# A change to a kernel

A Trainium2 kernel in raw Bass. Each change is traced through the code before it is run; then its result is given, and at the end why.

## The inputs

From the reference program:

~~~python
kernel_name = 'mk_gnn_resnorm_d2_gnn_r8_540b69'
~~~

The reference program's inputs, by name, type and shape:

~~~text
x: float32 [12500, 32]
src: int32 [212500]
dst: int32 [212500]
edge_attr_32: float32 [212500, 32]
edge_attr_4: float32 [212500, 4]
L1_gnn_W1: float32 [32, 64]
L1_gnn_b1: float32 [64]
L1_gnn_W2: float32 [64, 256]
L1_gnn_b2: float32 [256]
L1_gnn_si_w0: float32 [8, 8]
L1_gnn_si_w1: float32 [8, 8]
~~~

## The kernel

This version passes the check below. Parts that the changes do not touch are left out, as marked.

~~~python
import math
from contextlib import ExitStack
import concourse.bass as bass
from concourse import mybir
F32 = mybir.dt.float32
BF16 = mybir.dt.bfloat16
F16 = mybir.dt.float16
I32 = mybir.dt.int32
ALU = mybir.AluOpType
ACT = mybir.ActivationFunctionType
AX_X = mybir.AxisListType.X
RMAX = bass.bass_isa.ReduceOp.max
P = 128
TPG = 4
GPC = 4
TPC = TPG * GPC
SPC = 2
TPS = TPC // SPC
SW = 76
TWIN = 11
UT = 11
QUARTERS = 4
QUARTER = TPC // QUARTERS
UPP = 8
DVE_TILES = (5,)
CPP = 5
UW = 104
# ... lines 28 to 30 left out
HB = 14
KR = 5
OHS = P + 2
LR = 15
GB = 14
SLACK = 40
WIDE = 512
D = 32
MUL = 8
HID = 64
WN = 4 * MUL * MUL
DM = 8 * MUL
ALPHA = 0.25
C110 = 1.0 / 3.0 ** 0.5
SI_SCALE = 1.0 / MUL ** 0.5
EPS = 1e-5
def gnn_program(nc, x_d, src_d, dst_d, first_d, efT_d, sh_d, w1_d, b1_d, w2_d, si_d, out_d):
    n_out = out_d.shape[0]
    NPAD = x_d.shape[0]
    NP = NPAD // P
    CHUNKS = src_d.shape[0]
    TILES = CHUNKS * TPC
# ... lines 53 to 55 left out
    NC = P
    SKIPS = -(-NP * D // WIDE)
    PAIRS = CHUNKS // 2
    PT = CPP * TPC + UPP * UT
    PATTERNS = -(-TILES // PT)
    U = PATTERNS * UPP
    DT = U * UT
    CG = (TILES - DT) // TPC
    LAST = TILES - UPP * UT
    REGULAR = (PATTERNS - 1) * PT
    RW = HR * TWIN
    LW = -(-RANGES * RW // 4) * 4
    RISE = n_out / CHUNKS
    NG = NP // GB
    HBS = NP // HB
    SPLITS = 2
# ... lines 72 to 75 left out
    assert NP % HB == 0 and (RANGES - 1) * HR < NP <= RANGES * HR and RW <= WIDE and CHUNKS % 4 == 0 and NP % GB == 0
    assert CG * TPC + DT == TILES and CG % 2 == 1 and UT * TWIN <= P and DT % TPC == 0 and NP * TWIN <= 2048
    def dve_evicts(i):
        return len(DVE_TILES) * (i // UT) + sum(t < i % UT for t in DVE_TILES)
    def act_evicts(i):
        return i - dve_evicts(i)
    def chunk_tile(n):
# ... lines 83 to 90 stand in the diff
        return [n for n in range(CG) if chunk_turn(n) == u]
    def last_chunk_of(g):
        return CHUNKS - 1 if g == NG - 1 else min(CHUNKS - 1, math.ceil((GB * P * (g + 1) + SLACK) / RISE) - 1)
    def turn_of(g):
        tiles = TPC * (last_chunk_of(g) + 1)
        unit = max(u for u in range(U) if unit_tile(u) < tiles)
        chunk = max(n for n in range(CG) if chunk_tile(n) < tiles)
# ... lines 98 to 109 left out
    def tile_of(slot):
        return slot // 2 + slot % 2 * TPS
    def slot_of(tile):
        return tile % TPS * 2 + tile // TPS
    def counted_tiles(row):
        return (row[:, 0:REGULAR].rearrange("p (n q) -> p n q", q=PT)[:, :, CPP * TPC:PT], row[:, LAST:TILES])
    def counted_places(t):
        return t[:, 0:DT - UPP * UT].rearrange("p (n q) -> p n q", q=UPP * UT), t[:, DT - UPP * UT:DT]
    ctx = ExitStack()
    with ctx:
        def sb(name, shape, dt=F32):
            return ctx.enter_context(nc.sbuf_tensor(name, shape, dt))
        def sem(name):
            return ctx.enter_context(nc.semaphore(name))
        y_d = nc.dram_tensor("scaled_x_table", (NPAD, D), F32).ap()
        x1_d = nc.dram_tensor("x1_table", (NPAD, D), F32).ap()
# ... lines 126 to 135 left out
        var = sb("var", [P, NP])
# ... lines 137 to 143 left out
        rel_tile = room[0][:, NC * D:NC * D + TILES // 2].bitcast(BF16)
# ... lines 145 to 150 left out
        lane = sb("lane", [P, NC, TPC], BF16)
# ... lines 152 to 156 left out
        lo2 = prod_all[0:CHUNKS, 1].rearrange("p t c i o -> p (t c i o)")[:, 896:896 + TPC * TWIN // 2].bitcast(BF16)
        count2 = prod_all[0:CHUNKS, 1].rearrange("p t c i o -> p (t c i o)")[:, 1024:1024 + TPC * TWIN // 2].bitcast(BF16)
        lane_i = sb("lane_i", [P, WIDE], I32)
        lane_f = sb("lane_f", [P, WIDE])
        ident = sb("ident", [P, P])
# ... lines 162 to 165 left out
        w1 = sb("w1", [P, GPC, HID])
        b1 = sb("b1", [2 * HID, 1])
        w2t = sb("w2t", [P, 2, 4, MUL, MUL])
        b2p = sb("b2p", [P, 2, WN], BF16)
        ones_b = sb("ones_b", [P, P], BF16)
        si = sb("si", [P, P])
        span = sb("span", [P, 4])
        spans = sb("spans", [P, 4])
        near_f = sb("near_f", [P, 6])
        near = sb("near", [P, 1], I32)
# ... lines 176 to 184 stand in the diff
        def staged(at, shape):
            size = 1
            for d in shape:
                size *= d
            names = "abc"[:len(shape)]
            return stage[:, at:at + size].rearrange(f"p ({' '.join(names)}) -> p {' '.join(names)}",
                                                    **dict(zip(names, shape)))
# ... lines 192 to 196 left out
        w2 = hT[0][:].rearrange("p (v f) -> p v f", v=2)
        b2t = hT[1][:, 0:WN].rearrange("p (c o i) -> p c o i", c=4, o=MUL)
        b2h = hT[1][:, WN:WN + WN // 2].bitcast(BF16)
# ... lines 200 to 203 left out
        key = sb("key", [P, DT])
        low = sb("low", [P, DT])
        dst_c = key
        high = oh_all[0][:].rearrange("p t w -> p (t w)")[:, 0:DT]
# ... lines 208 to 215 left out
        dsrc = flat[:, 0:DT].bitcast(I32)
# ... lines 217 to 221 left out
        tile_at_i = z_row[0:U].rearrange("p g f -> p (g f)")[:, 2 * P:2 * P + UT].bitcast(I32)
        tile_at = z_row[0:U].rearrange("p g f -> p (g f)")[:, 2 * P + 32:2 * P + 32 + UT]
        unit_rise = z_sq[:].rearrange("p g f -> p (g f)")[:, 3 * P - 32:3 * P - 32 + U]
        blocks = q_sb[:, 0:NP, :]
        picked = flat1[:, 0:HB * D].rearrange("p (h f) -> p h f", f=D)
        part_rows = flat1[:, 512:512 + HBS * D].rearrange("p (j f) -> p j f", f=D)
        ohhigh = flat1[:, 768:768 + NP]
# ... lines 229 to 234 stand in the diff
        ps_w = [ps[:, 2 * b:2 * b + 2, :].rearrange("p a (t n) -> p (a t) n", t=2) for b in range(2)]
        ps_h2 = ps[:, 4, :]
        ps_bank = [[ps[:, 2 * b + m, :] for m in range(2)] for b in range(2)]
        ps_pair = ps[:, 6, 0:SPC * SW].rearrange("p (s w) -> p s w", s=SPC)
# ... lines 239 to 250 left out
        ps_deg = ps[:, 7, 0:NP]
# ... lines 252 to 254 left out
        s_win = sem("s_win")
        s_pool_c = sem("s_pool_c")
# ... lines 257 to 265 left out
        s_ndoh = sem("s_ndoh")
        s_ndmm = sem("s_ndmm")
        s_doh = sem("s_doh")
        s_dmm = sem("s_dmm")
        s_degree = sem("s_degree")
# ... lines 271 to 277 stand in the diff
        s_src = sem("s_src")
        s_key = sem("s_key")
        s_member = sem("s_member")
# ... lines 281 to 303 left out
        s_pace = sem("s_pace")
# ... lines 305 to 309 left out
        s_edge = [sem(f"s_edge{k}") for k in range(2)]
        s_g = [[sem(f"s_g{l}_{k}") for k in range(2)] for l in range(2)]
        s_oh = [sem(f"s_oh{l}") for l in range(2)]
        s_sum = [sem(f"s_sum{l}") for l in range(2)]
# ... lines 314 to 330 left out
        s_b2 = sem("s_b2")
# ... lines 332 to 334 left out
        s_scal = sem("s_scal")
        s_ft = sem("s_ft")
# ... lines 337 to 348 left out
        def _(sp):
            sp.dma_start(dst_i[:], dst_d).then_inc(s_in, 16)
            sp.dma_start(first_tile_i, dst_d[0:1, :].to_broadcast([P, TILES])).then_inc(s_in, 16)
            sp.dma_start(first_i[:], first_d.to_broadcast([P, GROUPS])).then_inc(s_in, 16)
            sp.dma_start(tile_i, dst_d[0:1, :].rearrange("o (n t) -> (o n) t", t=TPC)).then_inc(s_in, 16)
            first_row = counted_tiles(dst_d[0:1, :])
            sp.dma_start(tile_at_i[0:U - UPP], first_row[0].rearrange("o n (v t) -> (o n) v t", t=UT)).then_inc(s_din, 16)
            sp.dma_start(tile_at_i[U - UPP:U], first_row[1].rearrange("o (v t) -> (o v) t", t=UT)).then_inc(s_din, 16)
            sp.dma_start(unit_first[:, 0:U - UPP].rearrange("o (n v) -> o n v", v=UPP),
                         first_row[0][:, :, 0::UT],
# ... lines 359 to 377 stand in the diff
            for m in range(HPC):
                sp.dma_start(w1[:, 2 * m:2 * m + 2, :], w1_d[:, m::HPC, :]).then_inc(s_win, 16)
# ... lines 380 to 401 stand in the diff
                sp.dma_start(y_v[:, c, :], blocks[:, c, :]).then_inc(s_table[0], 16)
            def load_edges(n):
# ... lines 404 to 424 stand in the diff
            for g in range(NG):
                sp.wait_ge(s_row[1], g + 1)
                a, b = g * GB, min((g + 1) * GB, full)
                if b > a:
                    sp.dma_start(out_d[a * P:b * P, :].rearrange("(h l) f -> l h f", l=P),
                                 q_sb[:, a:b, :]).then_inc(s_out, 16)
                    sent += 1
                if a <= full < (g + 1) * GB and rest:
                    sp.dma_start(out_d[full * P:n_out, :], q_sb[0:rest, full, :]).then_inc(s_out, 16)
                    sent += 1
            sp.wait_ge(s_out, 16 * sent)
        @block.gpsimd
        def _(pool):
            pool.iota(lane_i[:], [[1, WIDE]], base=0, channel_multiplier=0).then_inc(s_pool_c, 1)
            pool.memset(bounds[:, 0:1], 1.0 - TWIN).then_inc(s_bounds, 1)
            pool.memset(bounds[:, 1:2], 1.0 - SW).then_inc(s_bounds, 1)
            pool.memset(ident[:], 0.0).then_inc(s_pool_c, 1)
            pool.wait_ge(s_pool_c, 2)
# ... lines 443 to 453 left out
            pool.memset(places[:], 0.0).then_inc(s_pool_c, 1)
            def place(made, cols, base, pattern):
                pool.wait_ge(s_pool_c, made)
                pool.affine_select(out=places[:, cols], in_=places[:, cols], compare_op=ALU.not_equal, fill=1.0, base=base,
                                   pattern=pattern, channel_multiplier=1).then_inc(s_pool_c, 1)
# ... lines 459 to 462 left out
            pool.wait_ge(s_pool_c, 15)
            pool.memset(node_at, float(2 * WIDE)).then_inc(s_member, 1)
# ... lines 465 to 467 left out
            for v, (cols, base, pattern) in enumerate(((slice(0, MUL), 3 * MUL, [[-1, MUL]]),
                                                       (slice(0, MUL), 4 * MUL, [[-1, MUL]]),
                                                       (slice(MUL, D), 0, [[-1, MUL], [-MUL, 3]]),
                                                       (slice(MUL, D), 5 * MUL, [[-1, MUL], [-MUL, 3]]))):
                if v:
# ... lines 473 to 510 stand in the diff
                act.activation(sumT[layer], zero_b[0:sumT[layer].shape[0], 0:1].to_broadcast([sumT[layer].shape[0], SUMW]),
                               ACT.Copy).then_inc(s_zero, 1)
            act.wait_ge(s_bounds, 2)
            for v, places_of in enumerate((rel_tile, rel_b[:])):
# ... lines 515 to 521 left out
            act.wait_ge(s_pool_c, 15)
# ... lines 523 to 527 left out
            act.wait_ge(s_scaled, SPLITS)
            act.activation(table[:, :, 0:D], blocks, ACT.Copy).then_inc(s_high_part, 1)
# ... lines 530 to 549 left out
            def deviations(layer, g):
                cut = slice(g * GB, (g + 1) * GB)
# ... lines 552 to 607 left out
        def _(pe):
            ohhi_v = ohhi[:, 0:NP * TPC].rearrange("p (c t) -> p c t", t=TPC)
            ohlo_v = ohlo[:, 0:NC * TPC].rearrange("p (c t) -> p c t", t=TPC)
            ohhi_w = ohhi[:, 2048:2048 + NP * TPC].rearrange("p (c t) -> p c t", t=TPC)
            ohlo_w = ohlo[:, 2048:2048 + NC * TPC].rearrange("p (c t) -> p c t", t=TPC)
            pe.wait_ge(s_pool_c, 15)
            for n in range(CHUNKS):
                if n % 4 == 0:
                    pe.wait_ge(s_toh, n // 4 + 1)
                mm = pe.matmul(ps_count, ones_at[:, CHUNKS - n:2 * CHUNKS - n],
                               oht[:, n // 4 % 4, n % 4].rearrange("p w t -> p (w t)"),
                               start=(n == 0), stop=(n == CHUNKS - 1))
                if n % 4 == 3:
                    mm.then_inc(s_tmm, 1)
            pe.wait_ge(s_near, 1)
            all_near = pe.value_load(near[0:1, 0:1], min_val=0, max_val=1)
# ... lines 624 to 633 stand in the diff
                    for k, (a, b) in enumerate(((ohhi_v, ohlo_v), (ohhi_w, ohlo_w))):
                        pe.wait_ge(s_doh, 4 * i + 2 * k + 6)
                        for t in range(TPC):
                            mm = pe.matmul(ps_deg, b[:, :, t], a[:, :, t], start=False, stop=False)
                        mm.then_inc(s_dmm, 1)
            pe.matmul(ps_deg, zero_b[:], zero_b[:, 0:NP], start=False, stop=True).then_inc(s_degree, 1)
            pe.wait_ge(s_maxdeg, 1)
            pe.wait_ge(s_tile_at, 2)
            pe.transpose(ps_pos, node_at, ident[0:U, 0:U]).then_inc(s_tile_at, 1)
            chunks_in, units_in, groups_out = [0], [0], [0]
            def wait_sums_bank():
                if chunks_in[0]:
                    pe.wait_ge(s_acc[0], SPC * chunks_in[0])
# ... lines 647 to 650 left out
            def window_sums(n):
# ... lines 652 to 656 left out
                for t in range(TPC):
                    mm = pe.matmul(ps_sum[0][:, t // TPS, :], xg[k][:, t, :], oh[0][k][:, t, :],
                                   start=(t % TPS == 0), stop=(t % TPS == TPS - 1))
                mm.then_inc(s_sum[0], 1)
            def message_sums(n, tiles=range(TPS)):
# ... lines 662 to 667 left out
                for t in tiles:
                    mm = pe.matmul(ps_pair, msg[k][:, SPC * t:SPC * (t + 1), :].rearrange("p s f -> p (s f)"), oh[1][k][:, t::TPS, :],
# ... lines 670 to 672 left out
            def wide_sums(layer, rows, n, landed):
                HALVES = TPC // 2
                with pe.Fori(0, WIDES) as v:
# ... lines 676 to 679 left out
                    for m in range(HALVES):
                        pe.wait_ge(s_woh[layer], n * (WIDES * HALVES) + v * HALVES + m + 1)
                        for t in range(2):
                            row = 2 * m + t if layer == 0 else slot_of(2 * m + t)
                            mm = pe.matmul(ps_wide[layer], rows[:, row, :], wide_oh[layer][:, t, :],
# ... lines 685 to 763 left out
            with pe.Else():
                pe.wait_ge(s_key, 7)
                pe.wait_ge(s_pos, 1)
                for b in range(7):
                    for c in range(WIDE // P):
                        mm = pe.matmul(ps[:, b, c * P:(c + 1) * P], zero_b[:], zero_b[:], start=True, stop=True)
# ... lines 770 to 792 left out
            pe.wait_ge(s_row[0], NG)
            for q in range(SKIPS):
                if q >= 1:
                    pe.wait_ge(s_xtc, q)
                for b, (c, w) in enumerate(skip_pieces(q)):
                    mm = pe.transpose(ps_xt[0:w, b * P:(b + 1) * P], x_flat[:, c:c + w], ident[:])
                mm.then_inc(s_xt, 1)
# ... lines 800 to 802 left out
                for b, (c, w) in enumerate(skip_pieces(q)):
                    mm = pe.matmul(ps_si[:, b * P:b * P + w], x1T[q % 2][0:w, b * P:(b + 1) * P], si[0:w, 0:w],
                                   start=True, stop=True)
                mm.then_inc(s_si, 1)
            pe.wait_ge(s_sic, SKIPS)
            def hidden_pair(n, k, m, edges, first):
                if m == 0:
# ... lines 810 to 816 stand in the diff
                    pe.wait_ge(s_prod, 2 * (GPC * n + j - 1))
                for v in range(2):
                    pe.matmul(ps_bank[j % 2][v], ones_b[:],
                              b2p[:].rearrange("p h f -> p (h f)"), start=True, stop=False)
                pe.wait_ge(s_relu, HPC * n + j // 2 + 1)
                for v in range(2):
                    t = j % 2 * 2 + v
                    mm = pe.matmul(ps_bank[j % 2][v], hT[j // 2][:, t * P:(t + 1) * P],
                                   w2t[:].rearrange("p h c o i -> p (h c o i)"), start=False, stop=True)
                mm.then_inc(s_w, 1)
# ... lines 827 to 861 left out
        def _(dve):
# ... lines 863 to 876 left out
            def tile_one_hots(i):
                if i >= 4:
                    dve.wait_ge(s_tmm, i - 3)
                dve.tensor_tensor(oht[:, i % 4],
                                  rel_tile[:, 4 * TPC * i:4 * TPC * (i + 1)].rearrange("p (n t) -> p n t", t=TPC).unsqueeze(
                                      2).to_broadcast([P, 4, TWIN, TPC]),
                                  lane[:, 0:TWIN, :].unsqueeze(1).to_broadcast([P, 4, TWIN, TPC]),
                                  ALU.is_equal).then_inc(s_toh, 1)
# ... lines 885 to 901 left out
            for v in range(2):
                dve.tensor_tensor(rise_of[v], rows_of[v][..., UT - 1::UT], rows_of[v][..., 0::UT],
                                  ALU.subtract).then_inc(s_dve_c, 1)
# ... lines 905 to 907 left out
            step(dve.tensor_scalar(near_f[:, 4:5], near_f[:, 4:5], UW - TWIN + 0.5, None, ALU.is_le))
            step(dve.tensor_tensor(near_f[:, 3:4], near_f[:, 3:4], near_f[:, 4:5], ALU.mult))
            dve.wait_ge(s_member, 1)
            dve.wait_ge(s_din, 64)
            dve.tensor_tensor(tile_at, tile_at_i, tile_at_i[:, 0:1].to_broadcast([U, UT]), ALU.subtract).then_inc(s_tile_at, 1)
            dve.wait_ge(s_tile_at, 1)
# ... lines 914 to 926 stand in the diff
                return t[:, 2048 * k:2048 * (k + 1)].rearrange("p (c t) -> p c t", t=TPC)
            def degree_one_hots(i, k, n):
                cols = slice(n * TPC, n * TPC + TPC) if isinstance(n, int) else bass.ds(n * TPC, TPC)
                for v, m, oht in ((hi, NP, ohhi), (lo, NC, ohlo)):
                    dve.tensor_tensor(halves(oht, k)[:, 0:m, :], v[:, cols].unsqueeze(1).to_broadcast([P, m, TPC]),
                                      lane[:, 0:m, :], ALU.is_equal).then_inc(s_doh, 1)
            with dve.If(all_near == 1):
                dve.tensor_tensor(node_f.rearrange("p (w t) -> p w t", w=TWIN),
                                  tile_i.unsqueeze(1).to_broadcast([CHUNKS, TWIN, TPC]),
                                  lane_f[0:CHUNKS, 0:TWIN].unsqueeze(2).to_broadcast([CHUNKS, TWIN, TPC]),
                                  ALU.add).then_inc(s_ndoh, 1)
                dve.wait_ge(s_ndoh, 1)
                dve.tensor_copy(node_i, node_f).then_inc(s_ndoh, 1)
                dve.wait_ge(s_ndoh, 2)
                dve.tensor_scalar(part2_i, node_i, 7, None, ALU.logical_shift_right).then_inc(s_ndoh, 1)
                dve.wait_ge(s_ndoh, 3)
                dve.tensor_copy(hi2, part2_i).then_inc(s_ndoh, 1)
                dve.wait_ge(s_ndoh, 4)
                dve.tensor_scalar(part2_i, node_i, P - 1, None, ALU.bitwise_and).then_inc(s_ndoh, 1)
                dve.wait_ge(s_ndoh, 5)
                dve.tensor_copy(lo2, part2_i).then_inc(s_ndoh, 1)
# ... lines 948 to 963 stand in the diff
            with dve.Else():
                dve.wait_ge(s_toh, CHUNKS // 4)
                dve.tensor_scalar(part_i, dst_i[:], 7, None, ALU.logical_shift_right).then_inc(s_doh, 1)
# ... lines 967 to 969 left out
                dve.tensor_scalar(part_i, dst_i[:], P - 1, None, ALU.bitwise_and).then_inc(s_doh, 1)
# ... lines 971 to 973 left out
                for k in range(2):
                    degree_one_hots(0, k, k)
                with dve.Fori(1, PAIRS) as i:
# ... lines 977 to 982 stand in the diff
            step(dve.tensor_scalar(mean[:], deg[:], 1.0, None, ALU.min))
            dve.wait_ge(s_root, 1)
            step(dve.reciprocal(deg[:], root[:]))
            step(dve.tensor_tensor(dinv[:], deg[:], mean[:], ALU.mult))
            dve.wait_ge(s_xin, 16)
            for q in range(SPLITS):
# ... lines 989 to 1035 stand in the diff
                return t[:, bass.ds(first, count)]
            def one_hots(layer, n):
                k = n % 2
                if n >= 2:
                    dve.wait_ge(s_sum[layer], n - 1)
                a = chunk_tile(n) if layer == 0 else n * TPC
                spans_of = near_lanes[:, 0:SW] if layer == 0 else ps_mlane
                dve.tensor_tensor(oh[layer][k], rel_b[:, a:a + TPC].unsqueeze(2).to_broadcast([P, TPC, SW]),
                                  spans_of.unsqueeze(1).to_broadcast([P, TPC, SW]),
                                  ALU.is_equal).then_inc(s_oh[layer], 1)
            def load_bases(tile):
                at = tile // TPG
                _, found = nc.values_load_multi_w_load_instructions(
# ... lines 1049 to 1051 left out
            def add_sums(n, bases):
                dve.wait_ge(s_sum[1], n + 1)
                if n:
                    dve.wait_ge(s_acc[1], SPC * n)
                for v in range(SPC):
                    at = bass.ds(bases[v], SW)
                    part = slice(v * DM, (v + 1) * DM)
                    dve.tensor_tensor(sumT_all[part, at], sumT_all[part, at], ps_pair[part, v, :],
                                      ALU.add).then_inc(s_acc[1], 1)
            def add_wide_sums(layer, n, reduced=None, of=None):
                HALVES = TPC // 2
                dsts, first = (dst_f, n * TPC) if of is None else of
# ... lines 1064 to 1068 left out
                with dve.Fori(0, WIDES) as v:
# ... lines 1070 to 1080 left out
                    at = bass.ds(v * WIDE, WIDE)
# ... lines 1082 to 1177 left out
            def add_unit(u):
# ... lines 1179 to 1182 left out
                at = bass.ds(bases[u % 4], UW)
                dve.tensor_tensor(sumT_all[0:D3, at], sumT_all[0:D3, at], ps_unit, ALU.add).then_inc(s_dacc, 1)
                dense_adds[0] += 1
            def add_gathered(n, bases):
                dve.wait_ge(s_sum[0], n + 1)
                for v in range(SPC):
                    wait_adds()
                    at = bass.ds(bases[v], SW)
# ... lines 1191 to 1195 left out
            def add_picked_rows(m, t):
# ... lines 1197 to 1205 left out
                for j in range(HBS):
# ... lines 1207 to 1213 left out
                    dve.tensor_reduce(part_rows[:, j, :], picked.rearrange("p h f -> p f h"), AX_X,
                                      ALU.add).then_inc(s_pick, 1)
                dve.wait_ge(s_pick, tile * (2 * HBS) + 2 * HBS)
                dve.tensor_reduce(xg[0][:, bass.ds(t, 1), :].rearrange("p t f -> p (t f)"),
                                  part_rows.rearrange("p j f -> p f j"), AX_X, ALU.add).then_inc(s_xrow, 1)
            for layer in range(2):
                dve.sem_inc(s_wmm[layer], 1)
            dve.wait_ge(s_key, 7)
            dve.wait_ge(s_pos, 1)
            with dve.If(all_near == 1):
                for u in range(U + 2):
                    for t in range(UT):
# ... lines 1226 to 1228 left out
                        if 0 <= made < DT and made % UT in DVE_TILES:
                            evict(made // UT, made % UT)
                        if u == 0 and t == 3:
                            clear_pads(0)
                            rest_of_high_part()
                        if u == 0 and t == 4:
                            one_hots(0, 0)
                            one_hots(0, 1)
                        if u == 0 and t == 6:
                            low_part()
# ... lines 1239 to 1244 stand in the diff
                        if t == 4 and u >= 1:
                            for n in chunks_of(u - 1):
                                if n + 2 < CG:
# ... lines 1248 to 1252 left out
                        if t == 8 and 1 <= u <= U:
                            place_of(u - 1)
                        if t == 9 and u in groups_at:
                            g = groups_at[u]
                            fetch_rows(0, g, z_row[:])
# ... lines 1258 to 1263 stand in the diff
                dve.wait_ge(s_ohs, 1)
                dve.sem_inc(s_xrow, 1)
                dve.wait_ge(s_zero, 1)
                dve.sem_inc(s_var[0], NG - 1)
                dve.wait_ge(s_evict, act_evicts(DT))
                dve.tensor_copy(dst_f, dst_i[:]).then_inc(s_far, 1)
                for to, of in zip(counted_places(dst_c), counted_tiles(dst_i)):
                    dve.tensor_copy(to, of).then_inc(s_far, 1)
# ... lines 1272 to 1303 left out
            def products(n, k, j, first):
# ... lines 1305 to 1309 left out
                cut = slice(TPG * j, TPG * (j + 1))
# ... lines 1311 to 1397 left out
    w1, b1 = np.asarray(inputs["L1_gnn_W1"]), np.asarray(inputs["L1_gnn_b1"])
    w2, b2 = np.asarray(inputs["L1_gnn_W2"]), np.asarray(inputs["L1_gnn_b2"])
# ... lines 1400 to 1404 left out
    rows = -(-(n + 1) // P) * P
    def padded(a, count, value=0):
# ... lines 1407 to 1414 left out
    for to, of in enumerate((0, 1, 3, 2)):
# ... lines 1416 to 1442 left out
~~~

## The check

Each version is built for the chip and then run in the instruction-level simulator with its race detector on. The run must end, and the outputs must be finite and agree with the reference within bounds. A version can fail by a data race, a semaphore race, a deadlock, NaN or inf, wrong values, a read of memory that it has not written, or a refusal by the build. The simulator fills memory that was never written with NaN and refuses most reads of bytes that still belong to an earlier tile.

## Change 1, to the kernel above

~~~diff
--- before.py
+++ after.py
@@ -83,8 +83,13 @@
         return n // CPP * PT + n % CPP * TPC
     def unit_tile(u):
         return (u // UPP * PT + CPP * TPC if u < U - UPP else LAST) + u % UPP * UT
-    SRC_LOADS = sum(1 + (unit_tile(n * UPP) % TPC != 0) + ((unit_tile(n * UPP) + UPP * UT) % TPC != 0)
-                    for n in range(PATTERNS))
+    def loads_of(first, count):
+        return 1 + (first % TPC != 0) + ((first + count) % TPC != 0)
+    def gathered_in(n):
+        return min(CPP, CG - n * CPP) * TPC
+    SRC_LOADS = sum(loads_of(unit_tile(n * UPP), UPP * UT) for n in range(PATTERNS))
+    IDX_LOADS = sum(loads_of(n * PT, gathered_in(n)) for n in range(PATTERNS))
+    assert CG == sum(gathered_in(n) for n in range(PATTERNS)) // TPC
     def chunk_turn(n):
         return U * (n + 1) // CG
     def chunks_of(u):
@@ -176,9 +181,12 @@
         idx = [sb(f"idx{k}", [P, TPC], I32) for k in range(2)]
         xg = [sb(f"xg{k}", [P, TPC, D]) for k in range(2)]
         sh = [sb(f"sh{k}", [P, TPC, 4]) for k in range(2)]
-        efT = [sb(f"efT{k}", [P, TPG * P]) for k in range(2)]
+        efT_all = sb("efT_all", [P, 2, TPG * P])
+        efT = [efT_all[:, k] for k in range(2)]
+        idx0 = efT_all[:].rearrange("p k e -> p (k e)")[:, 0:CG * TPC].bitcast(I32)
         oh_all = [sb(f"oh{k}", [P, TPC, SW]) for k in range(2)]
         oh = [[o[:] for o in oh_all]] * 2
+        idx0_block = oh_all[1][:].rearrange("p t w -> p (t w)")[:, 0:CG * TPC].bitcast(I32)
         stage = sb("stage", [P, NP * D3 // 2])
         hi, lo = (stage[:, v * TILES // 2:(v + 1) * TILES // 2].bitcast(BF16) for v in range(2))
         table = stage[:].bitcast(BF16).rearrange("p (h f) -> p h f", f=D3)
@@ -229,6 +237,8 @@
         ohlowT = flat1[:, 896:896 + P // 2].bitcast(BF16)
         ohhi = z_sb[:, 0:64, :].rearrange("p c f -> p (c f)").bitcast(BF16)
         ohlo = q_sb[:, 0:64, :].rearrange("p c f -> p (c f)").bitcast(BF16)
+        LX = NC + TWIN - 1
+        lox = ohlo[0:CHUNKS, 0:TPC * LX].rearrange("p (t j) -> p t j", j=LX)
         oht = z_sb[:, 64:128, :].rearrange("p c f -> p (c f)").bitcast(BF16)[:, 0:16 * TPC * TWIN].rearrange(
             "p (b n w t) -> p b n w t", b=4, w=TWIN, t=TPC)
         ps = ctx.enter_context(nc.psum_tensor("ps", [P, 8, 512], F32))
@@ -271,7 +281,9 @@
         s_root = sem("s_root")
         s_w2x = sem("s_w2x")
         s_table = [sem("s_y_table"), sem("s_x1_table")]
-        s_idx = [[sem(f"s_idx{l}_{k}") for k in range(2)] for l in range(2)]
+        s_idx = [sem(f"s_idx{k}") for k in range(2)]
+        s_own = sem("s_own")
+        s_remap = sem("s_remap")
         s_begun = [sem(f"s_begun{l}") for l in range(2)]
         s_scaled = sem("s_scaled")
         s_din = sem("s_din")
@@ -359,19 +371,21 @@
                          allow_slow_non_contiguous=True).then_inc(s_din, 16)
             sp.dma_start(unit_first[:, U - UPP:U], first_row[1][:, 0::UT],
                          allow_slow_non_contiguous=True).then_inc(s_din, 16)
+            def load_sources(to, first, count, landed):
+                head, tail = -first % TPC, (first + count) % TPC
+                if head:
+                    sp.dma_start(to[:, 0:head], src_d[first // TPC][:, TPC - head:TPC]).then_inc(landed, 16)
+                c, full = (first + head) // TPC, (count - head - tail) // TPC
+                sp.dma_start(to[:, head:head + full * TPC].rearrange("p (n t) -> p n t", t=TPC),
+                             src_d[c:c + full].rearrange("n p t -> p n t")).then_inc(landed, 16)
+                if tail:
+                    sp.dma_start(to[:, count - tail:count], src_d[c + full][:, 0:tail]).then_inc(landed, 16)
             for n in range(PATTERNS):
-                to = dsrc[:, n * UPP * UT:(n + 1) * UPP * UT]
-                a = unit_tile(n * UPP)
-                head = -a % TPC
-                if head:
-                    sp.dma_start(to[:, 0:head], src_d[a // TPC][:, TPC - head:TPC]).then_inc(s_src, 16)
-                c, full = (a + head) // TPC, (UPP * UT - head) // TPC
-                sp.dma_start(to[:, head:head + full * TPC].rearrange("p (n t) -> p n t", t=TPC),
-                             src_d[c:c + full].rearrange("n p t -> p n t")).then_inc(s_src, 16)
-                tail = UPP * UT - head - full * TPC
-                if tail:
-                    sp.dma_start(to[:, head + full * TPC:UPP * UT], src_d[c + full][:, 0:tail]).then_inc(s_src, 16)
+                load_sources(dsrc[:, n * UPP * UT:(n + 1) * UPP * UT], unit_tile(n * UPP), UPP * UT, s_src)
             sp.dma_start(x_sb[:], x_d.rearrange("(h l) f -> l h f", l=P)).then_inc(s_xin, 16)
+            for n in range(PATTERNS):
+                a = n * CPP * TPC
+                load_sources(idx0[:, a:a + gathered_in(n)], n * PT, gathered_in(n), s_own)
             for b in range(2):
                 sp.dma_start(w2[b * HID:(b + 1) * HID, 0, :], w2_d[0:HID, :]).then_inc(s_win, 16)
             sp.dma_start(w2[:, 1, :], w2_d[HID:HID + 1, :].to_broadcast([P, WN])).then_inc(s_win, 16)
@@ -380,22 +394,14 @@
             for b in range(2):
                 sp.dma_start(b1[b * HID:(b + 1) * HID, :], b1_d).then_inc(s_win, 16)
             sp.dma_start(si[:], si_d).then_inc(s_win, 16)
-            def load_indices(layer, n):
+            def load_indices(n):
                 k = n % 2
                 if n >= 2:
-                    sp.wait_ge(s_g[layer][k], 16 * TPC * (n // 2))
-                elif layer == 1:
-                    sp.wait_ge(s_g[0][k], 16 * TPC * ((CG + 1 - k) // 2))
-                if layer == 0:
-                    for v in range(SPC):
-                        a = chunk_tile(n) + v * TPS
-                        sp.dma_start(idx[k][:, v * TPS:(v + 1) * TPS],
-                                     src_d[a // TPC][:, a % TPC:a % TPC + TPS]).then_inc(s_idx[0][k], 16)
-                else:
-                    sp.dma_start(idx[k][:], src_d[n]).then_inc(s_idx[1][k], 16)
+                    sp.wait_ge(s_g[1][k], 16 * TPC * (n // 2))
+                sp.dma_start(idx[k][:], src_d[n]).then_inc(s_idx[k], 16)
             for n in range(2):
-                load_indices(0, n)
-            y_v = y_d.rearrange("(h l) f -> l h f", l=P)
+                load_indices(n)
+            y_v = y_d.rearrange("(l h) f -> l h f", l=P)
             for q in range(SPLITS):
                 sp.wait_ge(s_scaled, q + 1)
                 c = slice(q * SC, (q + 1) * SC)
@@ -404,21 +410,20 @@
                 k = n % 2
                 if n >= 2:
                     sp.wait_ge(s_msg, 2 * (n - 1))
-                sp.dma_start(efT[k][:], efT_d[n]).then_inc(s_edge[k], 16)
+                sp.dma_start(efT[k], efT_d[n]).then_inc(s_edge[k], 16)
                 sp.dma_start(sh[k][:], sh_d[n]).then_inc(s_edge[k], 16)
-            for n in range(2, CG):
-                load_indices(0, n)
+            for k in range(2):
+                sp.wait_ge(s_g[0][k], 16 * TPC * ((CG + 1 - k) // 2))
             for n in range(2):
                 load_edges(n)
-                load_indices(1, n)
             x1_v = x1_d.rearrange("(h l) f -> l h f", l=P)
             for g in range(NG):
                 sp.wait_ge(s_row[0], g + 1)
                 sp.dma_start(blocks_of(x1_v, g), blocks_of(x_sb, g)).then_inc(s_table[1], 16)
-            load_indices(1, 2)
+            load_indices(2)
             for n in range(2, CHUNKS):
                 if n + 1 < CHUNKS:
-                    load_indices(1, n + 1)
+                    load_indices(n + 1)
                 load_edges(n)
             full, rest = n_out // P, n_out % P
             sent = 0
@@ -473,38 +478,39 @@
                     pool.wait_ge(s_places, v)
                 pool.affine_select(out=places[:, cols], in_=places[:, cols], compare_op=ALU.not_equal, fill=1.0,
                                    base=-DM - base, pattern=pattern, channel_multiplier=1).then_inc(s_places, 1)
-            def gather(layer, k, i, rows, table):
-                loads = SPC if layer == 0 else 1
-                pool.wait_ge(s_idx[layer][k], 16 * loads * i + 16 * loads)
-                if not isinstance(i, int) or i:
-                    if layer == 0:
-                        pool.wait_ge(s_sum[0], 2 * i + k - 1)
-                    else:
-                        pool.wait_ge(s_ft, 2 * (2 * i + k - 1))
-                        pool.wait_ge(s_scal, 2 * (2 * i + k - 1))
-                elif layer == 0:
-                    pool.wait_ge(s_table[0], 16 * SPLITS)
-                else:
-                    pool.wait_ge(s_sum[0], CG)
-                    pool.wait_ge(s_table[1], 16 * NG)
-                pool.sem_inc(s_begun[layer], 1)
+            pool.wait_ge(s_remap, 2)
+            pool.tensor_scalar(idx0, idx0, NP, None, ALU.mult).then_inc(s_remap, 1)
+            pool.wait_ge(s_remap, 3)
+            pool.tensor_tensor(idx0, idx0, idx0_block, ALU.add).then_inc(s_remap, 1)
+            def gather_rows(to, table, at, landed):
+                pool.indirect_dma_start(to, None, table, bass.IndirectOffsetOnAxis(ap=at, axis=0)).then_inc(landed, 16)
+            pool.wait_ge(s_remap, 4)
+            pool.wait_ge(s_table[0], 16 * SPLITS)
+            for n in range(CG):
+                if n >= 2:
+                    pool.wait_ge(s_sum[0], n - 1)
+                pool.sem_inc(s_begun[0], 1)
                 for t in range(TPC):
-                    if layer == 0 and t % QUARTER == 0 and (not isinstance(i, int) or i):
-                        pool.wait_ge(s_pace, QUARTERS * (2 * i + k - 2) + t // QUARTER + 1)
+                    if n >= 2 and t % QUARTER == 0:
+                        pool.wait_ge(s_pace, QUARTERS * (n - 2) + t // QUARTER + 1)
                         pool.sem_inc(s_begun[0], 1)
-                    tile = t if layer == 0 else tile_of(t)
-                    pool.indirect_dma_start(
-                        rows[k][:, t, :], None, table,
-                        bass.IndirectOffsetOnAxis(ap=idx[k][:, tile:tile + 1], axis=0),
-                    ).then_inc(s_g[layer][k], 16)
-            for layer, rows, source, pairs in ((0, xg, y_d, CG // 2), (1, xg, x1_d, PAIRS)):
+                    gather_rows(xg[n % 2][:, t, :], y_d, idx0[:, n * TPC + t:n * TPC + t + 1], s_g[0][n % 2])
+            def gather(k, i):
+                pool.wait_ge(s_idx[k], 16 * i + 16)
+                if not isinstance(i, int):
+                    pool.wait_ge(s_ft, 2 * (2 * i + k - 1))
+                    pool.wait_ge(s_scal, 2 * (2 * i + k - 1))
+                pool.sem_inc(s_begun[1], 1)
+                for t in range(TPC):
+                    tile = tile_of(t)
+                    gather_rows(xg[k][:, t, :], x1_d, idx[k][:, tile:tile + 1], s_g[1][k])
+            pool.wait_ge(s_sum[0], CG)
+            pool.wait_ge(s_table[1], 16 * NG)
+            for k in range(2):
+                gather(k, 0)
+            with pool.Fori(1, PAIRS) as i:
                 for k in range(2):
-                    gather(layer, k, 0, rows, source)
-                with pool.Fori(1, pairs) as i:
-                    for k in range(2):
-                        gather(layer, k, i, rows, source)
-                if layer == 0:
-                    gather(0, 0, CG // 2, rows, source)
+                    gather(k, i)
         @block.scalar
         def _(act):
             def clear_sums(layer):
@@ -624,10 +630,10 @@
             pe.matmul(ps_deg, zero_b[:], zero_b[:, 0:NP], start=True, stop=False)
             with pe.If(all_near == 1):
                 for i in range(TWIN):
-                    a, b = ((ohhi_v, ohlo_v), (ohhi_w, ohlo_w))[i % 2]
-                    pe.wait_ge(s_ndoh, 3 * i + 10)
+                    a = (ohhi_v, ohhi_w)[i % 2]
+                    pe.wait_ge(s_ndoh, 2 * i + 11)
                     for t in range(TPC):
-                        mm = pe.matmul(ps_deg, b[0:CHUNKS, :, t], a[0:CHUNKS, :, t], start=False, stop=False)
+                        mm = pe.matmul(ps_deg, lox[:, t, TWIN - 1 - i:LX - i], a[0:CHUNKS, :, t], start=False, stop=False)
                     mm.then_inc(s_ndmm, 1)
             with pe.Else():
                 with pe.Fori(0, PAIRS) as i:
@@ -810,7 +816,7 @@
                     pe.wait_ge(s_edge[k], edges)
                 if not first:
                     pe.wait_ge(s_relu, HPC * n + m)
-                pe.matmul(ps_h2, w1[:, 2 * m:2 * m + 2, :].rearrange("p g h -> p (g h)"), efT[k][:],
+                pe.matmul(ps_h2, w1[:, 2 * m:2 * m + 2, :].rearrange("p g h -> p (g h)"), efT[k],
                           start=True, stop=True).then_inc(s_h, 1)
             def weights(n, j, first=False):
                 if not first:
@@ -914,13 +920,13 @@
             dve.tensor_tensor(node_at[:, 0:UT * TWIN].rearrange("u (t w) -> u t w", w=TWIN),
                               tile_at.unsqueeze(2).to_broadcast([U, UT, TWIN]),
                               lane_f[0:U, 0:TWIN].unsqueeze(1).to_broadcast([U, UT, TWIN]), ALU.add).then_inc(s_tile_at, 1)
+            for i in range(4, CHUNKS // 4):
+                tile_one_hots(i)
             dve.wait_ge(s_span, 1)
             step(dve.tensor_reduce(near_f[:, 0:1], spans[:], AX_X, ALU.max))
             step(dve.tensor_scalar(near_f[:, 2:3], near_f[:, 0:1], 0.5, None, ALU.is_le))
             step(dve.tensor_tensor(near_f[:, 2:3], near_f[:, 2:3], near_f[:, 3:4], ALU.mult))
             dve.tensor_copy(near[:], near_f[:, 2:3]).then_inc(s_near, 1)
-            for i in range(4, CHUNKS // 4):
-                tile_one_hots(i)
             dve.wait_ge(s_near, 1)
             all_near = dve.value_load(near[0:1, 0:1], min_val=0, max_val=1)
             def halves(t, k):
@@ -948,16 +954,19 @@
                 dve.wait_ge(s_tmm, CHUNKS // 4)
                 dve.tensor_copy(count2, ps_count).then_inc(s_ndoh, 1)
                 dve.wait_ge(s_ndoh, 7)
+                dve.tensor_tensor(lox[:, :, TWIN - 1:LX], lo2[:, 0:TPC].unsqueeze(2).to_broadcast([CHUNKS, TPC, NC]),
+                                  lane_f[0:CHUNKS, 0:NC].unsqueeze(1).to_broadcast([CHUNKS, TPC, NC]),
+                                  ALU.is_equal).then_inc(s_ndoh, 1)
+                dve.wait_ge(s_ndoh, 8)
+                dve.tensor_copy(lox[:, :, 0:TWIN - 1], lox[:, :, NC:LX]).then_inc(s_ndoh, 1)
                 for i in range(TWIN):
                     if i >= 2:
                         dve.wait_ge(s_ndmm, i - 1)
                     cut = slice(TPC * i, TPC * (i + 1))
-                    ahi, alo = (halves(o, i % 2)[0:CHUNKS] for o in (ohhi, ohlo))
+                    ahi = halves(ohhi, i % 2)[0:CHUNKS]
                     dve.tensor_tensor(ahi[:, 0:NP, :], hi2[:, cut].unsqueeze(1).to_broadcast([CHUNKS, NP, TPC]),
                                       lane[0:CHUNKS, 0:NP, :], ALU.is_equal).then_inc(s_ndoh, 1)
-                    dve.tensor_tensor(alo, lo2[:, cut].unsqueeze(1).to_broadcast([CHUNKS, NC, TPC]),
-                                      lane[0:CHUNKS, 0:NC, :], ALU.is_equal).then_inc(s_ndoh, 1)
-                    dve.wait_ge(s_ndoh, 3 * i + 8)
+                    dve.wait_ge(s_ndoh, 2 * i + 10)
                     dve.tensor_tensor(ahi[:, 0:NP, :], ahi[:, 0:NP, :],
                                       count2[:, cut].unsqueeze(1).to_broadcast([CHUNKS, NP, TPC]),
                                       ALU.mult).then_inc(s_ndoh, 1)
@@ -977,6 +986,22 @@
                     for k in range(2):
                         dve.wait_ge(s_dmm, 2 * i + k - 1)
                         degree_one_hots(i, k, 2 * i + k)
+            dve.wait_ge(s_own, 16 * IDX_LOADS)
+            dve.tensor_scalar(idx0_block, idx0, 7, None, ALU.logical_shift_right).then_inc(s_remap, 1)
+            dve.wait_ge(s_remap, 1)
+            dve.tensor_scalar(idx0, idx0, P - 1, None, ALU.bitwise_and).then_inc(s_remap, 1)
+            dve.memset(var[:], 1.0).then_inc(s_key, 1)
+            dve.wait_ge(s_src, 16 * SRC_LOADS)
+            dve.tensor_scalar(low[:].bitcast(I32), dsrc, P - 1, None, ALU.bitwise_and).then_inc(s_key, 1)
+            dve.tensor_scalar(key[:].bitcast(I32), dsrc, 7, None, ALU.logical_shift_right).then_inc(s_key, 1)
+            dve.wait_ge(s_key, 2)
+            dve.tensor_copy(low[:], low[:].bitcast(I32)).then_inc(s_key, 1)
+            dve.wait_ge(s_key, 3)
+            dve.tensor_copy(high, key[:].bitcast(I32)).then_inc(s_key, 1)
+            dve.wait_ge(s_key, 5)
+            for to, of, offset in zip(counted_places(key), counted_places(high), counted_tiles(rel_tile)):
+                dve.scalar_tensor_tensor(out=to, in0=of, scalar=float(TWIN), in1=offset, op0=ALU.mult,
+                                         op1=ALU.add).then_inc(s_key, 1)
             dve.wait_ge(s_degree, 1)
             step(dve.tensor_copy(deg[:], ps_deg))
             dve.tensor_scalar(root[:], deg[:], 1.0, None, ALU.max).then_inc(s_maxdeg, 1)
@@ -989,47 +1014,36 @@
                 c = slice(q * SC, (q + 1) * SC)
                 dve.tensor_tensor(blocks[:, c, :], x_sb[:, c, :],
                                   dinv[:, c].unsqueeze(2).to_broadcast([P, SC, D]), ALU.mult).then_inc(s_scaled, 1)
-            dve.memset(var[:], 1.0).then_inc(s_key, 1)
-            dve.wait_ge(s_src, 16 * SRC_LOADS)
-            dve.tensor_scalar(low[:].bitcast(I32), dsrc, P - 1, None, ALU.bitwise_and).then_inc(s_key, 1)
-            dve.tensor_scalar(key[:].bitcast(I32), dsrc, 7, None, ALU.logical_shift_right).then_inc(s_key, 1)
-            dve.wait_ge(s_key, 2)
-            dve.tensor_copy(low[:], low[:].bitcast(I32)).then_inc(s_key, 1)
-            dve.wait_ge(s_key, 3)
-            dve.tensor_copy(high, key[:].bitcast(I32)).then_inc(s_key, 1)
-            dve.wait_ge(s_key, 5)
-            for to, of, offset in zip(counted_places(key), counted_places(high), counted_tiles(rel_tile)):
-                dve.scalar_tensor_tensor(out=to, in0=of, scalar=float(TWIN), in1=offset, op0=ALU.mult,
-                                         op1=ALU.add).then_inc(s_key, 1)
             dve.wait_ge(s_tile_at, 3)
             dve.tensor_copy(pos[:], ps_pos).then_inc(s_pos, 1)
-            dve.wait_ge(s_win, 128)
-            dve.wait_ge(s_pool_c, 3)
             dve.memset(eps[:], EPS).then_inc(s_w2x, 1)
-            dve.memset(w2t[:], 0.0).then_inc(s_w2x, 1)
-            dve.tensor_scalar(w2, w2, ALPHA, None, ALU.mult).then_inc(s_w2x, 1)
-            dve.wait_ge(s_w2x, 3)
-            dve.tensor_scalar(w2[:, :, 128:192], w2[:, :, 128:192], C110, None, ALU.mult).then_inc(s_w2x, 1)
-            dve.scalar_tensor_tensor(out=si[:], in0=si[:], scalar=SI_SCALE, in1=ident[:], op0=ALU.mult,
-                                     op1=ALU.add).then_inc(s_w2x, 1)
-            dve.wait_ge(s_w2x, 5)
-            w2v = w2.rearrange("p v (c i o) -> p v c i o", c=4, i=MUL)
-            for to, of in [(w2t[b * HID:(b + 1) * HID, b], w2v[b * HID:(b + 1) * HID, 0]) for b in range(2)] + [
-                    (b2t, w2v[:, 1])]:
-                dve.tensor_copy(to[:, 0:2].rearrange("p c o i -> p c i o"), of[:, 1:3]).then_inc(s_w2x, 1)
-                dve.tensor_copy(to[:, 2:4].rearrange("p c o i -> p c i o"), of[:, 0:4:3]).then_inc(s_w2x, 1)
-            dve.memset(ones_b[:], 1.0).then_inc(s_b2, 1)
-            dve.memset(b2p[:], 0.0).then_inc(s_b2, 1)
-            dve.wait_ge(s_w2x, 11)
-            b2f = b2t.rearrange("p c o i -> p (c o i)")
-            for v in range(3):
-                dve.wait_ge(s_b2, 3 * v + 2)
-                part = slice(32 * v, 32 * v + 1)
-                dve.tensor_copy(b2p[part], b2f[part].unsqueeze(1).to_broadcast([1, 2, WN])).then_inc(s_b2, 1)
-                if v < 2:
-                    dve.tensor_copy(b2h, b2f).then_inc(s_b2, 1)
-                    dve.wait_ge(s_b2, 3 * v + 4)
-                    dve.tensor_tensor(b2f, b2f, b2h, ALU.subtract).then_inc(s_b2, 1)
+            def prepare_weights():
+                dve.wait_ge(s_win, 128)
+                dve.wait_ge(s_pool_c, 3)
+                dve.memset(w2t[:], 0.0).then_inc(s_w2x, 1)
+                dve.tensor_scalar(w2, w2, ALPHA, None, ALU.mult).then_inc(s_w2x, 1)
+                dve.wait_ge(s_w2x, 3)
+                dve.tensor_scalar(w2[:, :, 128:192], w2[:, :, 128:192], C110, None, ALU.mult).then_inc(s_w2x, 1)
+                dve.scalar_tensor_tensor(out=si[:], in0=si[:], scalar=SI_SCALE, in1=ident[:], op0=ALU.mult,
+                                         op1=ALU.add).then_inc(s_w2x, 1)
+                dve.wait_ge(s_w2x, 5)
+                w2v = w2.rearrange("p v (c i o) -> p v c i o", c=4, i=MUL)
+                for to, of in [(w2t[b * HID:(b + 1) * HID, b], w2v[b * HID:(b + 1) * HID, 0]) for b in range(2)] + [
+                        (b2t, w2v[:, 1])]:
+                    dve.tensor_copy(to[:, 0:2].rearrange("p c o i -> p c i o"), of[:, 1:3]).then_inc(s_w2x, 1)
+                    dve.tensor_copy(to[:, 2:4].rearrange("p c o i -> p c i o"), of[:, 0:4:3]).then_inc(s_w2x, 1)
+                dve.memset(ones_b[:], 1.0).then_inc(s_b2, 1)
+                dve.memset(b2p[:], 0.0).then_inc(s_b2, 1)
+                dve.wait_ge(s_w2x, 11)
+                b2f = b2t.rearrange("p c o i -> p (c o i)")
+                for v in range(3):
+                    dve.wait_ge(s_b2, 3 * v + 2)
+                    part = slice(32 * v, 32 * v + 1)
+                    dve.tensor_copy(b2p[part], b2f[part].unsqueeze(1).to_broadcast([1, 2, WN])).then_inc(s_b2, 1)
+                    if v < 2:
+                        dve.tensor_copy(b2h, b2f).then_inc(s_b2, 1)
+                        dve.wait_ge(s_b2, 3 * v + 4)
+                        dve.tensor_tensor(b2f, b2f, b2h, ALU.subtract).then_inc(s_b2, 1)
             def tiles(t, first, count):
                 if isinstance(first, int):
                     return t[:, first:first + count]
@@ -1239,6 +1253,8 @@
                             dve.wait_ge(s_low_part, 1)
                             clear_pads(1)
                             dve.wait_ge(s_zero, 1)
+                        if t == 0 and u == U + 1:
+                            prepare_weights()
                         if t == 1 and u >= 1:
                             for n in chunks_of(u - 1):
                                 add_gathered(n, load_bases(chunk_tile(n)))
@@ -1258,6 +1274,7 @@
                             centre(0, g, z_row[:]).then_inc(s_last[0] if g == NG - 1 else s_var[0], 1)
                 scale(0, NG - 1, z_row[:], NG)
             with dve.Else():
+                prepare_weights()
                 rest_of_high_part()
                 low_part()
                 dve.tensor_copy(ident_b[:], ident[:]).then_inc(s_ohs, 1)
~~~

### Trace

1. Hunks in order.
 - Load-count helpers: `loads_of`, `gathered_in`, `IDX_LOADS`, an assert on CG.
 - `efT_all` replaces two efT buffers; `idx0` aliases it, and `idx0_block` aliases `oh_all[1]`.
 - `lox` aliases `ohlo` (q_sb).
 - `s_idx` is flattened; `s_own` and `s_remap` are new.
 - SP: `load_sources`; idx0 loads; layer-0 index loads removed; `y_v` layout becomes `(l h)`; two `s_g[0]` waits precede edge loads.
 - Pool: remap arithmetic, layer-0 gathers unrolled, layer-1 loop kept.
 - PE: degree matmuls read `lox`; efT operand spelling.
 - DVE: `tile_one_hots` moved before `s_span`; `lox` built; remap; key block moved before `s_degree`; `prepare_weights` made a function called at `u == U + 1` or in Else.

2. Sizes. PT = 5*16 + 8*11 = 168 and DT = 88*PATTERNS. `DT % TPC == 0` needs PATTERNS even, and CG odd excludes multiples of 4. `high` takes DT columns of 16*76 = 1216, so PATTERNS is at most 13, and 10 is the largest admissible value. CG*TPC is then at most 49*16 = 784, under the 1024 columns of `efT_all` and the 1216 of `oh_all[1]`. Both aliases fit.

3. Do the idx0 loads agree with IDX_LOADS? For n=0, first 0 and count 80: head 0, full 5, tail 0, one DMA. For n=1, first 168: head 8, c = 11, full (80-8-8)/16 = 4, tail 8, three DMAs; `loads_of` gives 1+1+1. If CHUNKS is 104, CG is 49 and the last pattern has 4 chunks: first 1512, count 64, head 8, full 3, tail 8. If CHUNKS were 100, CG would be 45 and the last count 0, with head 8 cut from an empty slice. The printed lines do not give CHUNKS, so this stays a condition; the `min` fits a partial last pattern.

4. Is the remapped row right? `y_v = y_d.rearrange("(l h) f -> l h f", l=P)` puts node h*128+l at row l*NP+h. DVE makes `idx0_block` = idx >> 7 = h, then waits `s_remap` 1 and masks `idx0` to l (count 2). Pool multiplies by NP (3) and adds (4): l*NP+h. Values lie far below 2^24, and the Trainium skill's GPSIMD page says an all-32-bit integer add there is exact. Each Q7 core works on its own partitions, and waits at 3 and 4 stand between the Pool steps. Numbers agree.

5. Do layer-0 gather counts match the old ones? Old n = 2i+k: sum wait 2i+k-1 is now n-1, and pace 4*(2i+k-2) is now 4*(n-2). n=0 and 1 have no pace wait. Trip 2 waits `s_sum[0]` 1 and `s_pace` 1..4. Trip CG-1 waits CG-2. `s_begun[0]` gets one per chunk plus four from n=2, as before. The values are preserved.

6. Is `idx0` overwritten by `load_edges(0)` while a gather needs it? SP waits `16 * TPC * ((CG + 1 - k) // 2)` for both k. With CG=49 that is 25 even and 24 odd chunks, exactly all gathers. By the DMA page the full count means all data landed, so the index reads are over too. The efT side closes there.

7. Layer-1 indices: `load_indices(0)` and `(1)` have no wait, but `idx` has no layer-0 reader now. n=2 waits `s_g[1][0]` 256, and Pool's gather(k,0) waits `s_idx[k]` 16. Pair i waits 16*i+16. This chain is sound.

8. `lox`: 16*138 = 2208 bf16 of ohlo's 4096. Column j≥10 holds lo0 == j-10; columns 0..9 copy columns 128..137, that is, lo0 == 118+j. PE at i slices from 10-i, so element c tests lo0 == c-i, or 128+c-i when c<i. That equals (lo0+i) mod 128, the low part of tile+i; `lo2[:, 0:TPC]` is the w=0 row of the `(w t)` order. Counts: lo2 and count2 bring `s_ndoh` to 7, lox 8, wrap 9; trip i adds 10+2i and 11+2i. DVE waits 2i+10 and PE 2i+11; at i=0 these are 10 and 11, at i=10 they are 30 and 31. q_sb is rewritten by `blocks` only after `s_degree`. Values and order hold.

9. `tile_one_hots(4..)` before `s_span` waits `s_tmm` i-3, which PE supplies from its count loop without needing `s_near`. No cycle there. The moved key block needs `s_src` from SP and only DVE's own `s_key` increments; its internal counts are unchanged and it reads `high` before any layer-0 one-hot.

10. `prepare_weights` moves to u=U+1. `eps` stays early as the first `s_w2x` increment, so the inner waits 3, 5 and 11 still count right; `s_win` 128 is eight DMAs (3 w2, 2 w1, 2 b1, si). Whether ACT or PE waits high on `s_w2x` or `s_b2` before DVE reaches that turn lies in left-out lines, and it remains unresolved.

11. Who protects `idx0_block` after its read? Pool executes `pool.tensor_tensor(idx0, idx0, idx0_block, ALU.add).then_inc(s_remap, 1)`. The same bytes, `oh_all[1]` columns from 0, are written by DVE in `one_hots(0, 1)` at u=0, t=4. Its only wait is `if n >= 2: dve.wait_ge(s_sum[layer], n - 1)`, absent for n=1. DVE's only printed `s_remap` wait is for 1, its own increment.

12. Could another wait order them? After remap DVE waits `s_src` (SP), `s_key` (itself), `s_degree` (PE), `s_root`, `s_xin` (SP), `s_tile_at` 3 (PE's transpose) and `s_pos` (itself). PE's transpose waits `s_maxdeg` and `s_tile_at`, neither raised by Pool after the add. None of these printed waits carries Pool's fourth `s_remap` increment. `s_member` and `s_pool_c` belong to Pool's earlier constants. The first later Pool signal is `s_begun[0]`; no printed line waits for it, and lines 1226 to 1228 of the u loop are left out. On printed lines the read and the later write are unordered, although DVE has much work between them and the values would probably be right in practice.

13. Weighing. Index arithmetic, `lox`, counts and efT reuse close. The fault the printed code supports is a write after read on `oh_all[1]` between Pool's add and DVE's `one_hots(0, 1)`, which a race detector would report whatever the timing. A hidden `s_begun[0]` wait on DVE would close it. Lesser risks are an empty last pattern (build refusal) and a hidden early wait on prepared weights (deadlock). The forecast is a data race, held with moderate confidence.

Verdict before the run: it fails with a data race (chance of passing: 45 in 100).

### Result

The version failed with a data race.

~~~text
RaceCondition: Single-core race (core 0)
WRITE(oh1) without proper synchronization with prior op READ(oh1) which is Pool instruction #32, but this WRITE is only synchronized with Pool instructions through #25.
Prior Instruction I-728 :  PL TensorTensor wait:S[s_remap]>=3 out=[dt.int32@efT_all_set:[[1024, 128], [1, 784]]] in=[dt.int32@efT_all_set:[[1024, 128], [1, 784]], dt.int32@oh1_set:[[1216, 128], [1, 784]]] op=AluOpType.add  update:S[s_remap]++1
Current Instruction I-27154 : DVE TensorTensor out=[dt.float32@oh1_set:[[1216, 128], [1, 1216]]] in=[dt.bfloat16@rel_b_set+16:[[1664, 128], [1, 16], [0, 76]], dt.float16@near_lanes_set:[[1092, 128], [0, 16], [1, 76]]] op=AluOpType.is_equal  update:S[s_oh0]++1
~~~

## Trying a fix

Steps 11 and 12 found it: Pool's `s_remap` add (I-728, Pool #32) reads `oh1` through `idx0_block`; DVE's write, I-27154, knows Pool only through #25. A repair can carry count 4 to DVE; one wait before the `all_near` branch covers both arms.

~~~diff
--- before.py
+++ after.py
@@ -1235,4 +1235,5 @@
             dve.wait_ge(s_key, 7)
             dve.wait_ge(s_pos, 1)
+            dve.wait_ge(s_remap, 4)
             with dve.If(all_near == 1):
                 for u in range(U + 2):
~~~

Count 4 is reached only by Pool's add, since DVE gives the first two increments and Pool's multiply the third, so the write of `oh1` then follows the read. DVE has issued its own two long before, and Pool's two steps wait on nothing later, so no cycle arises. The remaining risk is a hidden second fault, chiefly around the late `prepare_weights` and the left-out waits on `s_w2x` or `s_b2`. Chance of passing: 82 in 100.

The patched version passed the check.

The pass confirms that Pool's fourth `s_remap` increment supplies the missing order; the patched version was not run on a chip. The patch cures the fault and keeps the whole change. In the `all_near` arm it also holds back the DVE work before `one_hots(0, 1)`, which does not need the wait, so that overlap with Pool's remap is given up. Whether the Else arm needs it rests on left-out lines.

## Why change 1 failed

The deciding rule is in the Trainium skill's overview: engines run independently, so a semaphore has to order a write after another engine's read. In the passing kernel the same `one_hots(0, 1)` needed no such wait, because no printed Pool line read `oh_all[1]`.

On a chip nothing orders the two either, and an early overwrite would give bad row indices. DVE does much work in between, so whether it would strike is not run.

The trace in hindsight. Steps 11 and 12 decided it. Step 12 left room for a hidden wait on `s_begun[0]`; "only synchronized with Pool instructions through #25" settles that no left-out wait covers the add. Step 3's condition is settled too: 784 columns / 16 gives CG = 49, so the last pattern holds 49 - 9*5 = 4 chunks and no slice is empty. Step 10's doubt about left-out waits on the moved weight preparation is settled in the simulator by the patched version's pass, which keeps that move.

To carry over. When a buffer is reused as scratch that another engine reads, check that the buffer's first later writer is ordered after that read has completed; a ring's first trips often carry no wait at all.
